# A change to a kernel

A Trainium2 kernel in raw Bass. Each change is traced through the code before it is run; then its result is given, and at the end why.

## The kernel

This version passes the check below. Parts that the changes do not touch are left out, as marked.

~~~python
# ... lines 1 to 3 stand in the diff
F32 = mybir.dt.float32
BF16 = mybir.dt.bfloat16
U32 = mybir.dt.uint32
ALU = mybir.AluOpType
ACT = mybir.ActivationFunctionType
AX = mybir.AxisListType
P = 128
EPS = 1e-5
BLOCKED = -float(2.0 ** 100)
def build(nc, t, out, stop=4):
    B, S, D = t["x"].shape
    _, T, C = t["ctx_768"].shape
    QT = S // P
    R = T - P
    STRIP = 32
    G4 = 4
    DH = 64
    H0 = t["L0_xattn_Wq"].shape[1] // DH
    H1 = t["L1_xattn_Wq"].shape[1] // DH
    E = t["L0_ffn_up_w"].shape[0]
    HS, DS = 16, 8
    XSCALE = float(DH) ** -0.5
    SSCALE = float(DS) ** -0.5
    EH = t["L1_ffn_W1"].shape[2]
    CHUNKS = [(c, min(P, G4 * T - c), list(range(c // T, (min(c + P, G4 * T) - 1) // T + 1)))
              for c in range(0, G4 * T, P)]
    BLOCKS = [(k, h) for k, (_, _, hs) in enumerate(CHUNKS) for h in hs]
    FIRST = [BLOCKS.index((k, hs[0])) for k, (_, _, hs) in enumerate(CHUNKS)]
    assert (B, S, D, DH, QT) == (2, 512, 128, 64, 4) and R <= STRIP and HS * DS == D and 2 * EH == P
    ctx = ExitStack()
    with ctx:
        def sb(name, shape, dt=F32):
            return ctx.enter_context(nc.sbuf_tensor(name, shape, dt))
        def sem(name):
            return ctx.enter_context(nc.semaphore(name))
# ... lines 39 to 49 left out
        OT_ = sb("OT", [P, (H0 // 2 + 1) * S])
        xh = sb("xh", [P, B, QT, D])
        xT = sb("xT", [P, B, S])
        ident = sb("ident", [P, P])
        identb = sb("identb", [P, P], BF16)
        rows = sb("rows", [16, P])
# ... lines 56 to 61 stand in the diff
        rstd = sb("rstd", [P, B, QT])
        v2 = sb("v2", [P, B, QT])
        r2 = sb("r2", [P, B, QT])
        ctxm = m.take(B * C).rearrange("p (b c) -> p b c", b=B)
        ctxr = m.take(B * C).rearrange("p (b c) -> p b c", b=B)[0:STRIP]
        ctxT = m.take(B * G4 * T).rearrange("p (b r k) -> p b r k", b=B, r=G4)
        masku = m.take(QT * T // 4, mybir.dt.uint8).rearrange("p (q k) -> p q k", q=QT)
        maskb = m.take(QT * T // 2, BF16).rearrange("p (q k) -> p q k", q=QT)
        Wqk = m.take(2 * D).rearrange("p (i d) -> p i d", i=2)
        maskf = OT_[:, 0:QT * T].rearrange("p (q k) -> p q k", q=QT)
        allow = sb("allow", [P, QT, 4])
        own = sb("own", [P, len(BLOCKS)])
        class Layer:
            pass
        xa = []
# ... lines 77 to 103 left out
        mx = sb("mx", [P, 2, QT, G4])
        nm = sb("nm", [P, 2, QT, G4])
# ... lines 106 to 117 left out
        ex = sb("ex", [P, B, QT, E])
# ... lines 119 to 153 left out
        W = {k: sem(f"ld_{k}") for k in ("x", "ctx", "rows", "mask", "Wq0", "Wk0", "Wv0", "Wo0", "bo", "gate",
                                         "upw", "dnw", "Wq1", "Wk1", "Wv1", "Wo1", "Wg", "Ws", "W1", "W2")}
        ident_ready = sem("ident_ready")
        consts = sem("consts")
# ... lines 158 to 160 left out
        nm_ready = sem("nm_ready")
# ... lines 162 to 166 left out
        mask_ready = sem("mask_ready")
        mp_ready = sem("mp_ready")
        lg_ready = sem("lg_ready")
        ex_ready = sem("ex_ready")
# ... lines 171 to 184 left out
        units = [[(b, g) for b in range(B) for g in range(H // G4)] for H in (H0, H1, HS)]
# ... lines 186 to 188 left out
        before = [0, len(units[0]), len(units[0]) + len(units[1])]
        def filled(eng, key):
            ring, buf, turn = at[key]
            eng.wait_ge(FULL[ring][buf], turn + 1)
            return RING[ring][buf]
        def freed(key):
            ring, buf, _ = at[key]
            return FREE[ring][buf]
        def taken(eng, key):
            eng.wait_ge(freed(key), at[key][2] + 1)
# ... lines 199 to 203 left out
        def _(pe):
            mm = nc.tensor.matmul
            tr = nc.tensor.transpose
            def claim(ring, key):
                buf, turn = uses[ring] % 2, uses[ring] // 2
                uses[ring] += 1
                assert key not in at, key
                at[key] = (ring, buf, turn)
                if turn:
                    pe.wait_ge(FREE[ring][buf], turn)
                return RING[ring][buf]
            def full(key):
                return FULL[at[key][0]][at[key][1]]
            def xt(stage, b):
                pe.wait_ge(xh_ready, stage * B + b + 1)
                ps = claim("C", ("xT", stage, b))
                for q in range(QT):
                    last = tr(ps[:, q * P:(q + 1) * P], xh[:, b, q, :], ident[:, :])
                last.then_inc(full(("xT", stage, b)), 1)
# ... lines 223 to 237 left out
            def weightsT(a):
                n = a.n
                pe.wait_ge(W[f"Wq{n}"], 16)
                for c0 in range(0, a.H // 2, 4):
# ... lines 242 to 244 left out
                    last.then_inc(full(("wqT", n, c0)), 1)
            def keysT(a):
                n = a.n
                pe.wait_ge(W[f"Wk{n}"], 16)
                pe.wait_ge(ctx_ready, 1)
                pe.wait_ge(ctx_pads, n + 1)
                for c in range(a.H // 2):
                    ps = claim("C", ("kT", n, c))
                    mm(ps[:, 0:B * T].rearrange("p (b k) -> p b k", b=B), a.Wk[:, c * P:(c + 1) * P],
                       ctxT[:, :, 0, :], start=True, stop=True).then_inc(full(("kT", n, c)), 1)
            def keys(a, h):
                n, c = a.n, h // 2
                taken(pe, ("wqT", n, c // 4 * 4))
                taken(pe, ("kT", n, c))
                if n == 0 and h == 0:
                    pe.wait_ge(kt_pads, 1)
# ... lines 261 to 301 stand in the diff
                        ps = claim("TTCTC"[k], ("pt", n, u, k))
                        for q in range(QT):
                            last = tr(ps[0:size, q * P:(q + 1) * P], Pq[:, q, c0:c0 + size], ident[:, :])
                        last.then_inc(full(("pt", n, u, k)), 1)
                def values(u, q):
                    b, g = uu[u]
                    if q == 0:
                        if n == 0 and u == 0:
                            pe.wait_ge(consts, 2)
# ... lines 311 to 320 left out
                    last.then_inc(full(("pv", n, u, q)), 1)
                def outT(u):
                    taken(pe, ("pv", n, u, QT - 1))
                    for c in range(2):
# ... lines 325 to 327 left out
                        last.then_inc(full(("oT", n, u, c)), 1)
                def project(u):
                    b, g = uu[u]
                    pe.wait_ge(W[f"Wo{n}"], 16)
                    taken(pe, ("oT", n, u, 1))
                    ps = claim("C", ("proj", n, b))
                    for q in range(QT):
                        for c in range(a.H // 2):
# ... lines 336 to 358 stand in the diff
                    weightsT(xa[1])
                    keysT(xa[1])
                outT(len(uu) - 1)
# ... lines 362 to 365 left out
            def ffn(n):
                for b in range(B):
                    xt(1 + 3 * n, b)
                    taken(pe, ("xT", 1 + 3 * n, b))
                    if n == 0:
                        taken(pe, "gateT")
                        pe.wait_ge(W["upw"], 32)
                    else:
                        pe.wait_ge(W["Wg"], 16)
                        pe.wait_ge(W["W1"], 16)
# ... lines 376 to 379 left out
                    last.then_inc(full(("gate", n, b)), 1)
                    ups = E + 1 if n == 0 else E // 2
                    for e in range(ups):
                        ps = claim("T", ("up", n, b, e))
# ... lines 384 to 390 stand in the diff
                    ps = claim("C", ("cT", n, b))
                    for q in range(QT):
                        last = tr(ps[0:3 * E, q * 64:(q + 1) * 64].bitcast(BF16),
                                  cparts[:, b, q, :, :].rearrange("p a e -> p (a e)"), identb[:, :])
                    last.then_inc(full(("cT", n, b)), 1)
                    if n == 0:
# ... lines 397 to 399 left out
                        last.then_inc(full(("combT", b)), 1)
                        if b == 0:
                            pe.wait_ge(consts, 3)
                def weights(b, e):
# ... lines 404 to 411 left out
                    last.then_inc(full(("cb", n, b, e)), 1)
                def downs(b, q):
# ... lines 414 to 430 left out
                    if q == QT - 1:
                        last.then_inc(full(("dn", n, b)), 1)
# ... lines 433 to 440 left out
                for q in range(QT):
                    downs(0, q)
# ... lines 443 to 448 stand in the diff
                pe.wait_ge(wqk_ready, 4)
                xt(3, b)
                taken(pe, ("xT", 3, b))
                for i in range(2):
                    ps = claim("C", ("qk", b, i))
                    mm(ps[:, :], Wqk[:, i, :], xT[:, b, :],
                       start=True, stop=True).then_inc(full(("qk", b, i)), 1)
# ... lines 456 to 459 left out
                last.then_inc(full(("vs", b)), 1)
            def self_attention():
# ... lines 462 to 484 left out
                def maxima(u):
                    pe.wait_ge(mp_ready, u + 1)
                    ps = claim("T", ("smT", u))
                    for q in range(QT):
                        last = tr(ps[0:8, q * 64:(q + 1) * 64].bitcast(BF16),
                                  mparts[:, u % 2, q, :, :].rearrange("p a h -> p (a h)"), identb[:, :])
                    last.then_inc(full(("smT", u)), 1)
# ... lines 492 to 516 left out
                for u in range(len(uu)):
# ... lines 518 to 521 left out
                    for kt in range(QT):
                        for j in range(G4):
                            h = G4 * g + j
                            ps = claim("T", ("sst", u, kt, j))
                            mm(ps[:, :], stackk[b][:, h, kt * P:(kt + 1) * P], stackq[b][:, h // 2, :],
                               start=True, stop=True).then_inc(full(("sst", u, kt, j)), 1)
# ... lines 528 to 545 left out
                row_project(B - 1)
            context()
            weightsT(xa[0])
# ... lines 549 to 555 stand in the diff
            cross(xa[1], ahead=AHEAD)
            self_attention()
            ffn(1)
        @block.scalar
        def _(act):
            A = nc.scalar
            cp = A.copy
            def xt(stage, b):
                ps = filled(act, ("xT", stage, b))
                if stage in (0, 3, 4):
                    c = {0: 0, 3: 2, 4: 4}[stage]
                    if (stage, b) == (0, 0):
                        taken(act, "cols")
                    A.activation(xT[:, b, :], ps[:, :], ACT.Identity, bias=cols[:, c + 1:c + 2],
                                 scale=cols[:, c:c + 1]).then_inc(freed(("xT", stage, b)), 1)
                else:
                    cp(xT[:, b, :], ps[:, :]).then_inc(freed(("xT", stage, b)), 1)
            def keysT(a):
                for c in range(0, a.H // 2, 2):
                    ps = filled(act, ("kT", a.n, c))
                    for i in range(2):
                        r = slice(DH * i, DH * (i + 1))
                        last = cp(a.KT[r, 2 * c + i, :, :].rearrange("p b k -> p (b k)"), ps[r, 0:B * T])
                    last.then_inc(freed(("kT", a.n, c)), 1)
            def keys(a, h):
# ... lines 581 to 599 stand in the diff
                act.wait_ge(vpads_ready, b + 1)
                cp(VS[b][:, :, :, 0:DS], ps[:, :].rearrange("p (q h d) -> p q h d", q=QT, h=HS))\
                    .then_inc(freed(("vs", b)), 1)
            def cross(a, ahead=None):
                n, uu = a.n, units[a.n]
                def outT(u):
                    b, g = uu[u]
                    for c in range(2):
                        ps = filled(act, ("oT", n, u, c))
                        cp(OT[:, 2 * g + c, :], ps[:, :]).then_inc(freed(("oT", n, u, c)), 1)
                def exponentials(u, q0, q1):
                    if u == len(uu):
                        return
                    if uu[u][1] == 0 and q0 == 0:
                        xt(2 * n, uu[u][0])
                    for q in range(q0, q1):
                        ps = filled(act, ("s", n, u, q))
                        act.wait_ge(nm_ready, QT * (n * len(units[0]) + u) + q + 1)
                        for j in range(G4):
                            c = 512 * (j // 2) + T * (j % 2)
# ... lines 620 to 626 stand in the diff
                        ps = filled(act, ("pt", n, u, k))
                        cp(PT[0:size, k, :], ps[0:size, :]).then_inc(freed(("pt", n, u, k)), 1)
                    exponentials(u + 1, 0, 2)
# ... lines 630 to 637 left out
                if n == 0:
                    for h in (0, 2):
                        keys(xa[1], h)
# ... lines 641 to 648 stand in the diff
                            A.activation(hidden(b)[:, e, :], ps[:, :], ACT.Silu, bias=cols[:, 6 + e:7 + e])\
                                .then_inc(freed(("up", n, b, e)), 1)
                        else:
# ... lines 652 to 658 stand in the diff
                    if n == 0:
                        ps = filled(act, ("combT", b))
                        cp(combT[:, b, :], ps[0:E, :]).then_inc(freed(("combT", b)), 1)
# ... lines 662 to 664 left out
            def self_attention():
                uu, G = units[2], HS // G4
                def maxima(u):
                    ps = filled(act, ("smT", u))
                    if u >= 2:
                        act.wait_ge(mrow_ready, 16 * 4 * (u - 1))
                    cp(mT[:, u % 2, :], ps[0:8, 0:256].bitcast(BF16)).then_inc(freed(("smT", u)), 1)
                def back(u):
                    ps = filled(act, ("spv", u))
                    cp(OS[:, u % 2, :], ps[:, :]).then_inc(freed(("spv", u)), 1)
                def row_outT(b):
                    ps = filled(act, ("onT", b))
                    cp(OT[:, b, :], ps[:, :]).then_inc(freed(("onT", b)), 1)
                maxima(0)
                self_in(1)
                for u in range(len(uu)):
# ... lines 681 to 683 left out
                    for kt in range(QT):
# ... lines 685 to 689 left out
                        for j in range(G4):
                            ps = filled(act, ("sst", u, kt, j))
                            A.activation(PT[:, 4 * kt + j, :], ps[:, :], ACT.Exp, scale=SSCALE)\
                                .then_inc(freed(("sst", u, kt, j)), 1)
# ... lines 694 to 699 left out
            act.dma_start(ctxm[:, :, :], t["ctx_768"][:, 0:P, :].rearrange("b k c -> k b c")).then_inc(W["ctx"], 16)
            act.dma_start(ctxr[0:R, :, :], t["ctx_768"][:, P:T, :].rearrange("b k c -> k b c")).then_inc(W["ctx"], 16)
            act.dma_start(xa[0].Wk[0:C, :], t["L0_xattn_Wkv"][:, 0:H0 * DH]).then_inc(W["Wk0"], 16)
            act.dma_start(xa[0].Wv[0:C, :], t["L0_xattn_Wkv"][:, H0 * DH:2 * H0 * DH]).then_inc(W["Wv0"], 16)
            ps = filled(act, "ctxT")
            rows_ = ps[0:C, 0:B * T].rearrange("c (b k) -> c b k", b=B)
            cp(ctxT[0:C, :, 0, :], rows_).then_inc(ctx_ready, 1)
            cp(ctxT[0:C, :, 1:G4, :], rows_.unsqueeze(2).broadcast_to([C, B, G4 - 1, T])).then_inc(freed("ctxT"), 1)
# ... lines 708 to 714 stand in the diff
            cp(gateT[:, :], ps[:, 0:E]).then_inc(freed("gateT"), 1)
            cross(xa[0])
            ffn(0)
# ... lines 718 to 721 left out
        def _(dve):
            V = nc.vector
            tt = V.tensor_tensor
            def seq(ins):
                link(dve, "dve", ins)
# ... lines 727 to 733 stand in the diff
                for q in range(QT):
                    ins = V.bn_aggr(mv[:, b, q, :], stats[:, b, q, :])
                ins.then_inc(stats_ready, 1)
            def normalise(stage, b):
                src = y if stage == 4 else x
                dve.wait_ge(rstd_ready, B * stage + b + 1)
                r = r2 if stage == 0 else rstd
                for q in range(QT):
                    dst = y if stage == 3 else xh
                    ins = V.tensor_scalar(dst[:, b, q, :], src[:, b, q, :], mv[:, b, q, 0:1], r[:, b, q:q + 1],
                                          ALU.subtract, ALU.mult)
                if stage == 3:
                    seq(ins)
                    ins = tt(xh[:, b, :, :], y[:, b, :, :],
                             r2[:, b, :].unsqueeze(2).broadcast_to([P, QT, D]), ALU.mult)
                ins.then_inc(xh_ready, 1)
            def norm(stage, b):
                statistics(stage, b)
                normalise(stage, b)
            def weightsT(a):
                for c0 in range(0, a.H // 2, 4):
                    ps = filled(dve, ("wqT", a.n, c0))
                    V.tensor_copy(a.WqT[:, c0:c0 + 4, :].rearrange("p c k -> p (c k)"), ps[:, :])\
                        .then_inc(freed(("wqT", a.n, c0)), 1)
            def keysT(a):
                for c in range(1, a.H // 2, 2):
                    ps = filled(dve, ("kT", a.n, c))
                    for i in range(2):
                        r = slice(DH * i, DH * (i + 1))
                        ins = V.tensor_copy(a.KT[r, 2 * c + i, :, :].rearrange("p b k -> p (b k)"), ps[r, 0:B * T])
                    ins.then_inc(freed(("kT", a.n, c)), 1)
            def keys(a, h):
# ... lines 766 to 782 stand in the diff
                seq(V.tensor_copy(hi, m))
                seq(tt(r, m, hi, ALU.subtract))
                V.tensor_copy(lo, r).then_inc(mp_ready, 1)
            def self_in(b):
                for i in range(2):
# ... lines 788 to 791 left out
                    V.tensor_copy(p1, ps[:, :]).then_inc(part_ready, 1)
                    dve.wait_ge(part_ready, 3 * (2 * b + i) + 1)
                    tt(qkr[:, i, :], ps[:, :], p1, ALU.subtract).then_inc(freed(("qk", b, i)), 1)
                    taken(dve, ("qk", b, i))
# ... lines 796 to 813 stand in the diff
                    z = rz[:, u % 2, q, :]
                    seq(V.reciprocal(z, v[:, :, DH]))
                    if n == 0:
                        seq(tt(z, z, allow[:, q, 2:3].broadcast_to([P, G4]), ALU.add))
                    tt(Ou[:, u % 2, q, :].rearrange("p (h d) -> p h d", h=G4), v[:, :, 0:DH],
                       z.unsqueeze(2).broadcast_to([P, G4, DH]), ALU.mult).then_inc(freed(("pv", n, u, q)), 1)
                def project(b):
                    dve.wait_ge(xb_ready, B * 2 * n + b + 1)
                    ps = filled(dve, ("proj", n, b))
                    row = x[:, b, :, :].rearrange("p q d -> p (q d)")
# ... lines 824 to 845 stand in the diff
                        normalise(2 * n + 1, uu[u - 1][0])
                if n == 0:
                    weightsT(xa[1])
# ... lines 849 to 853 left out
            def gate(n, b):
                l, e_, m, z = lg[:, b, :, :], ex[:, b, :, :], g1[:, b, :, 0:1], g1[:, b, :, 1:2]
                wide = [P, QT, E]
                ps = filled(dve, ("gate", n, b))
                V.tensor_copy(l.rearrange("p q e -> p (q e)"), ps[:, 0:QT * E]).then_inc(freed(("gate", n, b)), 1)
                taken(dve, ("gate", n, b))
                seq(V.tensor_reduce(g1[:, b, :, 0], l, AX.X, ALU.max))
                tt(e_, l, m.broadcast_to(wide), ALU.subtract).then_inc(lg_ready, 1)
                dve.wait_ge(ex_ready, B * n + b + 1)
                if n == 0:
                    seq(V.tensor_reduce(g1[:, b, :, 1], e_, AX.X, ALU.add))
                    seq(V.reciprocal(g1[:, b, :, 1], g1[:, b, :, 1]))
                    seq(tt(e_, e_, z.broadcast_to(wide), ALU.mult))
                    ranked = ex
                else:
                    ranked = lg
                for q in range(QT):
                    seq(V.max(top[:, b, q, :], ranked[:, b, q, :]))
                    seq(V.max_index(topi[:, b, q, :], top[:, b, q, :], ranked[:, b, q, :]))
                seq(V.tensor_copy(topf[:, b, :, :], topi[:, b, :, :]))
                if n == 0 and b == 0:
                    dve.wait_ge(consts, 3)
                for k in range(2):
                    ins = tt(oh[:, b, :, k, :], iota[:, :].unsqueeze(1).broadcast_to(wide),
                             topf[:, b, :, k:k + 1].broadcast_to(wide), ALU.is_equal)
                    seq(ins)
                seq(tt(oh[:, b, :, 0, :], oh[:, b, :, 0, :], oh[:, b, :, 1, :], ALU.add))
                c = comb[:, b, :, :]
                seq(tt(c, e_, oh[:, b, :, 0, :], ALU.mult))
                seq(V.tensor_reduce(g1[:, b, :, 2], c, AX.X, ALU.add))
                if n == 0:
                    seq(V.tensor_scalar(g1[:, b, :, 2], g1[:, b, :, 2], 1e-20, None, ALU.add))
                seq(V.reciprocal(g1[:, b, :, 3], g1[:, b, :, 2]))
                ins = tt(c, c, g1[:, b, :, 3:4].broadcast_to(wide), ALU.mult)
                seq(ins)
                p1, p2, p3 = (cparts[:, b, :, k, :] for k in range(3))
                r = cr[:, b, :, :]
                seq(V.tensor_copy(p1, c))
                seq(tt(r, c, p1, ALU.subtract))
                seq(V.tensor_copy(p2, r))
                tt(p3, r, p2, ALU.subtract).then_inc(cparts_ready, 1)
            def ffn(n):
# ... lines 896 to 898 left out
                for b in range(B):
                    for e in range(spread):
# ... lines 901 to 905 left out
                        tt(h, h, ps[:, :], ALU.mult).then_inc(freed(("cb", n, b, e)), 1)
                        if n == 0 and b == 0 and e % 4 == 3:
                            keys(xa[1], 5 + 2 * (e // 4))
                for b in range(B):
                    dve.wait_ge(xb_ready, B * (1 + 2 * n) + b + 1)
                    ps = filled(dve, ("dn", n, b))
                    row = x[:, b, :, :].rearrange("p q d -> p (q d)")
# ... lines 913 to 919 stand in the diff
                def maxima(count):
                    for _ in range(count):
                        u, k = next(pairs, (None, None))
                        if u is None:
                            return
                        ps = filled(dve, ("ss", u, k))
                        j = 2 * (k % 2)
                        V.tensor_reduce(mx[:, u % 2, k // 2, j:j + 2], ps[:, :].rearrange("p (i k) -> p i k", i=2),
                                        AX.X, ALU.max).then_inc(freed(("ss", u, k)), 1)
                        if k == 7:
                            taken(dve, ("ss", u, 7))
                            parts(u)
                def back(u):
# ... lines 933 to 937 left out
                    tt(On[:, :, G4 * g:G4 * (g + 1), :], v[:, :, :, 0:DS],
                       z.unsqueeze(3).broadcast_to([P, QT, G4, DS]), ALU.mult).then_inc(freed(("sO", u)), 1)
                def row_project(b):
                    ps = filled(dve, ("sproj", b))
                    row = y[:, b, :, :].rearrange("p q d -> p (q d)")
                    tt(row, ps[:, :], row, ALU.add).then_inc(freed(("sproj", b)), 1)
# ... lines 944 to 947 left out
                for u in range(len(uu)):
# ... lines 949 to 955 left out
                    maxima(3)
                back(len(uu) - 1)
                row_project(B - 1)
# ... lines 959 to 979 stand in the diff
            self_attention()
            ffn(1)
        @block.gpsimd
        def _(pool):
            G = nc.gpsimd
            def seq(ins):
                link(pool, "pool", ins)
# ... lines 987 to 993 left out
            seq(G.memset(ctxT[C:P, :, :, :], 0.0))
            seq(G.memset(xa[0].Wk[C:P, :], 0.0))
# ... lines 996 to 1001 stand in the diff
                for base, sign in ((c0 - T * h, 1), (T * (h + 1) - 1 - c0, -1)):
                    seq(G.affine_select(out=own[:, i:i + 1], in_=own[:, i:i + 1], compare_op=ALU.is_ge, fill=0.0,
                                        base=base, pattern=[[0, 1]], channel_multiplier=sign))
            G.memset(v2[:, :, :], 0.0).then_inc(consts, 1)
            pool.wait_ge(consts, 1)
# ... lines 1007 to 1009 left out
            ones(xa[0]).then_inc(consts, 1)
            pool.wait_ge(consts, 2)
            def norm(stage, b):
                pool.wait_ge(stats_ready, B * stage + b + 1)
                half = mhalf[:, 0:QT]
                twice = stage in (0, 3)
                seq(G.tensor_scalar(ve[:, b, :], mv[:, b, :, 1], EPS, None, ALU.add))
                ins = G.tensor_tensor(rstd[:, b, :], ve[:, b, :], half, ALU.pow)
                if twice:
                    seq(ins)
                    seq(G.tensor_tensor(v2[:, b, :], mv[:, b, :, 1], rstd[:, b, :], ALU.mult))
                    seq(G.tensor_tensor(v2[:, b, :], v2[:, b, :], rstd[:, b, :], ALU.mult))
                    seq(G.tensor_scalar(v2[:, b, :], v2[:, b, :], EPS, None, ALU.add))
                    ins = G.tensor_tensor(r2[:, b, :], v2[:, b, :], half, ALU.pow)
                    if stage == 0:
# ... lines 1025 to 1030 stand in the diff
                    pool.wait_ge(W["bo"], 48)
                o = x[:, b, :, :]
                G.tensor_tensor(o, o, bo[:, stage, :].unsqueeze(1).broadcast_to([P, QT, D]), ALU.add)\
                    .then_inc(xb_ready, 1)
            def expert_selections():
# ... lines 1036 to 1042 left out
                G.tensor_copy(iota[:, :], iotai[:, :]).then_inc(consts, 1)
                pool.wait_ge(consts, 3)
# ... lines 1045 to 1050 left out
            G.memset(xa[1].KT[0:DH, 1:H1:2, :, :], 0.0).then_inc(ctx_pads, 1)
# ... lines 1052 to 1056 left out
            pool.wait_ge(W["Ws"], 64)
            for i in range(2):
                for par in range(2):
                    G.tensor_copy(Wqk[:, i, 64 * par:64 * (par + 1)].rearrange("p (d c) -> p c d", d=DS),
# ... lines 1061 to 1070 stand in the diff
                for par in range(2):
                    r = slice(32 + 64 * par, 64 + 64 * par)
                    seq(G.memset(stackk[b][r, par:HS:2, :], -1.0))
# ... lines 1074 to 1083 left out
            seq(G.memset(VS[1][:, :, :, DS:STRIP], 0.0))
            G.memset(VS[1][:, :, :, DS:DS + 1], 1.0).then_inc(vpads_ready, 1)
            for b in range(B):
# ... lines 1087 to 1101 stand in the diff
                load(rows[i:i + 1, :], row(t[k]), "rows")
            load(rows[6:14, :], t["L0_ffn_up_b"], "rows")
            load(rows[14:15, :], row(t["L0_ffn_sh_up_b"]), "rows")
            load(gwr[:, :], t["L0_ffn_gate_w"], "gate")
# ... lines 1106 to 1181 left out
~~~

## The check

Each version is built for the chip and then run in the instruction-level simulator with its race detector on. The run must end, and the outputs must be finite and agree with the reference within bounds. A version can fail by a data race, a semaphore race, a deadlock, NaN or inf, wrong values, a read of memory that it has not written, or a refusal by the build. The simulator fills memory that was never written with NaN and refuses most reads of bytes that still belong to an earlier tile.

## Change 1, to the kernel above

~~~diff
--- before.py
+++ after.py
@@ -1,3 +1,4 @@
+import math
 from contextlib import ExitStack
 import concourse.bass as bass
 from concourse import mybir
@@ -56,6 +57,7 @@
         cols = sb("cols", [P, 16])
         bo = sb("bo", [P, 3, D])
         mhalf = sb("mhalf", [P, 16])
+        euler = sb("euler", [P, QT * E])
         stats = sb("stats", [P, B, QT, 6])
         mv = sb("mv", [P, B, QT, 2])
         ve = sb("ve", [P, B, QT])
@@ -261,41 +263,43 @@
                 ps = claim("T", ("kp", n, h))
                 mm(ps[:, 0:B * T], a.WqT[:, c, :], a.KT[:, h, :, :].rearrange("p b k -> p (b k)"),
                    start=True, stop=True).then_inc(full(("kp", n, h)), 1)
-            def context_values(a):
+            def context_values(a, b, ks):
                 n = a.n
-                pe.wait_ge(W[f"Wv{n}"], 16)
-                taken(pe, "ctxT")
+                if b == 0 and ks[0] == 0:
+                    pe.wait_ge(W[f"Wv{n}"], 16)
+                    taken(pe, "ctxT")
                 wv = a.Wv[:, :].rearrange("c (g j d) -> c g j d", j=G4, d=DH)
-                for b in range(B):
-                    for k, (c0, size, hs) in enumerate(CHUNKS):
-                        ps = claim("S", ("v", n, b, k))
-                        o = ps[0:size, 0:a.G * len(hs) * DH].rearrange("p (g j d) -> p g j d", g=a.G, d=DH)
-                        mm(o, ctxT[:, b, :, :].rearrange("c r k -> c (r k)")[:, c0:c0 + size],
-                           wv[:, :, hs[0]:hs[-1] + 1, :], start=True, stop=True).then_inc(full(("v", n, b, k)), 1)
+                for k in ks:
+                    c0, size, hs = CHUNKS[k]
+                    ps = claim("C", ("v", n, b, k))
+                    o = ps[0:size, 0:a.G * len(hs) * DH].rearrange("p (g j d) -> p g j d", g=a.G, d=DH)
+                    mm(o, ctxT[:, b, :, :].rearrange("c r k -> c (r k)")[:, c0:c0 + size],
+                       wv[:, :, hs[0]:hs[-1] + 1, :], start=True, stop=True).then_inc(full(("v", n, b, k)), 1)
+            def scores(a, u, q):
+                n, uu = a.n, units[a.n]
+                if u == len(uu):
+                    return
+                b, g = uu[u]
+                if q == 0:
+                    if n == 0 and u == 0:
+                        pe.wait_ge(mask_ready, 1)
+                    if g == 0:
+                        xt(2 * n, b)
+                        taken(pe, ("xT", 2 * n, b))
+                    taken(pe, ("kp", n, G4 * g + 2))
+                    taken(pe, ("kp", n, G4 * g + 3))
+                ps = claim("S", ("s", n, u, q))
+                for i in range(2):
+                    last = mm(ps[:, 512 * i:512 * i + 2 * T], xT[:, b, q * P:(q + 1) * P],
+                              a.KP[:, b, G4 * g + 2 * i:G4 * g + 2 * i + 2, :].rearrange("p h k -> p (h k)"),
+                              start=True, stop=(n == 1))
+                    if n == 0:
+                        last = mm(ps[:, 512 * i:512 * i + 2 * T].rearrange("p (j k) -> p j k", j=2),
+                                  identb[:, :], maskb[:, q, :].unsqueeze(1).broadcast_to([P, 2, T]),
+                                  start=False, stop=True)
+                last.then_inc(full(("s", n, u, q)), 1)
             def cross(a, ahead=None):
                 n, uu = a.n, units[a.n]
-                def scores(u, q):
-                    if u == len(uu):
-                        return
-                    b, g = uu[u]
-                    if q == 0:
-                        if n == 0 and u == 0:
-                            pe.wait_ge(mask_ready, 1)
-                        if g == 0:
-                            xt(2 * n, b)
-                            taken(pe, ("xT", 2 * n, b))
-                        taken(pe, ("kp", n, G4 * g + 2))
-                        taken(pe, ("kp", n, G4 * g + 3))
-                    ps = claim("S", ("s", n, u, q))
-                    for i in range(2):
-                        last = mm(ps[:, 512 * i:512 * i + 2 * T], xT[:, b, q * P:(q + 1) * P],
-                                  a.KP[:, b, G4 * g + 2 * i:G4 * g + 2 * i + 2, :].rearrange("p h k -> p (h k)"),
-                                  start=True, stop=(n == 1))
-                        if n == 0:
-                            last = mm(ps[:, 512 * i:512 * i + 2 * T].rearrange("p (j k) -> p j k", j=2),
-                                      identb[:, :], maskb[:, q, :].unsqueeze(1).broadcast_to([P, 2, T]),
-                                      start=False, stop=True)
-                    last.then_inc(full(("s", n, u, q)), 1)
                 def turn(u):
                     taken(pe, ("s", n, u, QT - 1))
                     for k, (c0, size, hs) in enumerate(CHUNKS):
@@ -336,23 +340,32 @@
                             last = mm(ps[:, q * D:(q + 1) * D], OT[:, c, q * P:(q + 1) * P], a.Wo[:, c, :],
                                       start=(c == 0), stop=(c == a.H // 2 - 1))
                     last.then_inc(full(("proj", n, b)), 1)
-                for q in range(QT):
-                    scores(0, q)
+                if n == 0:
+                    scores(a, 0, 0)
+                scores(a, 0, 1)
+                if n == 0:
+                    context_values(a, 0, (0, 1, 2, 3, 4))
+                scores(a, 0, 2)
+                if n == 0:
+                    context_values(a, 1, (0, 1))
+                scores(a, 0, 3)
+                if n == 0:
+                    context_values(a, 1, (2, 3, 4))
                 for u in range(len(uu)):
                     row_end = u and uu[u - 1][1] == a.G - 1
                     turn(u)
-                    scores(u + 1, 0)
-                    scores(u + 1, 1)
+                    scores(a, u + 1, 0)
+                    scores(a, u + 1, 1)
                     if u:
                         outT(u - 1)
                     if ahead == u:
                         self_in(0)
                     values(u, 0)
-                    scores(u + 1, 2)
+                    scores(a, u + 1, 2)
                     if row_end:
                         project(u - 1)
                     values(u, 1)
-                    scores(u + 1, 3)
+                    scores(a, u + 1, 3)
                     values(u, 2)
                     values(u, 3)
                 if n == 0:
@@ -384,7 +397,8 @@
                         w = upw[:, e, :] if n == 0 else W1[:, 2 * e:2 * e + 2, :].rearrange("p e h -> p (e h)")
                         mm(ps[:, :], w, xT[:, b, :], start=True, stop=True).then_inc(full(("up", n, b, e)), 1)
                 if n == 0:
-                    context_values(xa[1])
+                    for b in range(B):
+                        context_values(xa[1], b, (0, 1, 2, 3, 4))
                 spread = E if n == 0 else E // 2
                 def rows_(b):
                     pe.wait_ge(cparts_ready, B * n + b + 1)
@@ -443,6 +457,8 @@
                     for e in range(2 + q * (spread - 2) // QT, 2 + (q + 1) * (spread - 2) // QT):
                         weights(1, e)
                 for q in range(QT):
+                    if n == 0 and q == 2:
+                        scores(xa[1], 0, 0)
                     downs(1, q)
             def self_in(b):
                 pe.wait_ge(W["Ws"], 64)
@@ -549,7 +565,6 @@
             keysT(xa[0])
             for h in range(H0):
                 keys(xa[0], h)
-            context_values(xa[0])
             columns()
             cross(xa[0])
             ffn(0)
@@ -581,19 +596,16 @@
                 ps = filled(act, ("kp", a.n, h))
                 cp(a.KP[:, :, h, :], ps[:, 0:B * T].rearrange("p (b k) -> p b k", b=B))\
                     .then_inc(freed(("kp", a.n, h)), 1)
-            def context_values(a):
+            def context_values(a, b, ks):
                 n = a.n
-                if n == 0:
-                    act.wait_ge(consts, 1)
-                for b in range(B):
-                    for k in range(0, len(CHUNKS), 2 if n == 0 else 1):
-                        c0, size, hs = CHUNKS[k]
-                        ps = filled(act, ("v", n, b, k))
-                        v = ps[0:size, 0:a.G * len(hs) * DH].rearrange("p (g j d) -> p g j d", g=a.G, d=DH)
-                        for j in range(len(hs)):
-                            last = A.activation(a.VB[0:size, b, :, FIRST[k] + j, 0:DH], v[:, :, j, :], ACT.Copy,
-                                                scale=own[0:size, FIRST[k] + j:FIRST[k] + j + 1])
-                        last.then_inc(freed(("v", n, b, k)), 1)
+                for k in ks:
+                    c0, size, hs = CHUNKS[k]
+                    ps = filled(act, ("v", n, b, k))
+                    v = ps[0:size, 0:a.G * len(hs) * DH].rearrange("p (g j d) -> p g j d", g=a.G, d=DH)
+                    for j in range(len(hs)):
+                        last = A.activation(a.VB[0:size, b, :, FIRST[k] + j, 0:DH], v[:, :, j, :], ACT.Copy,
+                                            scale=own[0:size, FIRST[k] + j:FIRST[k] + j + 1])
+                    last.then_inc(freed(("v", n, b, k)), 1)
             def self_in(b):
                 xt(3, b)
                 ps = filled(act, ("vs", b))
@@ -620,7 +632,16 @@
                             last = A.activation(Pq[:, q, j * T:(j + 1) * T], ps[:, c:c + T], ACT.Exp,
                                                 bias=nm[:, u % 2, q, j:j + 1], scale=XSCALE)
                         last.then_inc(freed(("s", n, u, q)), 1)
-                exponentials(0, 0, QT)
+                exponentials(0, 0, 2)
+                if n == 0:
+                    act.wait_ge(consts, 1)
+                    context_values(a, 0, (0, 2, 4))
+                exponentials(0, 2, 3)
+                if n == 0:
+                    context_values(a, 1, (0,))
+                exponentials(0, 3, 4)
+                if n == 0:
+                    context_values(a, 1, (2, 4))
                 for u in range(len(uu)):
                     for k in range(0, len(CHUNKS), 2):
                         size = CHUNKS[k][1]
@@ -641,8 +662,6 @@
             def ffn(n):
                 for b in range(B):
                     xt(1 + 3 * n, b)
-                    act.wait_ge(lg_ready, B * n + b + 1)
-                    A.activation(ex[:, b, :, :], ex[:, b, :, :], ACT.Exp).then_inc(ex_ready, 1)
                     for e in range(E + 1 if n == 0 else E // 2):
                         ps = filled(act, ("up", n, b, e))
                         if n == 0:
@@ -652,7 +671,8 @@
                             A.activation(hidden(b)[:, e, :], ps[:, :], ACT.Relu)\
                                 .then_inc(freed(("up", n, b, e)), 1)
                 if n == 0:
-                    context_values(xa[1])
+                    for b in range(B):
+                        context_values(xa[1], b, (0, 1, 2, 3, 4))
                 for b in range(B):
                     ps = filled(act, ("cT", n, b))
                     cp(cT[:, b, :], ps[0:3 * E, 0:256].bitcast(BF16)).then_inc(freed(("cT", n, b)), 1)
@@ -708,7 +728,6 @@
             keysT(xa[0])
             for h in range(0, H0, 2):
                 keys(xa[0], h)
-            context_values(xa[0])
             ps = filled(act, "cols")
             cp(cols[:, 0:15], ps[:, 0:15]).then_inc(freed("cols"), 1)
             ps = filled(act, "gateT")
@@ -727,7 +746,7 @@
             def statistics(stage, b):
                 src = y if stage == 4 else x
                 if stage == 0:
-                    dve.wait_ge(W["x"], 16 * (b + 1))
+                    dve.wait_ge(W["x"], 16 * B)
                 for q in range(QT):
                     ins = V.bn_stats(stats[:, b, q, :], src[:, b, q, :])
                 seq(ins)
@@ -766,17 +785,15 @@
                 ps = filled(dve, ("kp", a.n, h))
                 V.tensor_copy(a.KP[:, :, h, :], ps[:, 0:B * T].rearrange("p (b k) -> p b k", b=B))\
                     .then_inc(freed(("kp", a.n, h)), 1)
-            def context_values(a):
-                dve.wait_ge(consts, 1)
-                for b in range(B):
-                    for k in range(1, len(CHUNKS), 2):
-                        c0, size, hs = CHUNKS[k]
-                        ps = filled(dve, ("v", a.n, b, k))
-                        v = ps[0:size, 0:a.G * len(hs) * DH].rearrange("p (g j d) -> p g j d", g=a.G, d=DH)
-                        for j in range(len(hs)):
-                            ins = V.tensor_scalar(a.VB[0:size, b, :, FIRST[k] + j, 0:DH], v[:, :, j, :],
-                                                  own[0:size, FIRST[k] + j:FIRST[k] + j + 1], None, ALU.mult)
-                        ins.then_inc(freed(("v", a.n, b, k)), 1)
+            def context_values(a, b, ks):
+                for k in ks:
+                    c0, size, hs = CHUNKS[k]
+                    ps = filled(dve, ("v", a.n, b, k))
+                    v = ps[0:size, 0:a.G * len(hs) * DH].rearrange("p (g j d) -> p g j d", g=a.G, d=DH)
+                    for j in range(len(hs)):
+                        ins = V.tensor_scalar(a.VB[0:size, b, :, FIRST[k] + j, 0:DH], v[:, :, j, :],
+                                              own[0:size, FIRST[k] + j:FIRST[k] + j + 1], None, ALU.mult)
+                    ins.then_inc(freed(("v", a.n, b, k)), 1)
             def parts(u):
                 m, r = mx[:, u % 2, :, :], mr[:, u % 2, :, :]
                 hi, lo = (mparts[:, u % 2, :, a, :] for a in range(2))
@@ -796,18 +813,19 @@
                     V.tensor_copy(p2, qkr[:, i, :]).then_inc(part_ready, 1)
                     dve.wait_ge(part_ready, 3 * (2 * b + i) + 2)
                     tt(p3, qkr[:, i, :], p2, ALU.subtract).then_inc(part_ready, 1)
+            def maxima(a, u, q0, q1):
+                n, uu = a.n, units[a.n]
+                if u == len(uu):
+                    return
+                for q in range(q0, q1):
+                    ps = filled(dve, ("s", n, u, q))
+                    seq(V.tensor_reduce(mx[:, u % 2, q, :],
+                                        ps[:, :].rearrange("p (i k) -> p i k", i=2)[:, :, 0:2 * T].rearrange(
+                                            "p i (j k) -> p i j k", j=2), AX.X, ALU.max))
+                    V.tensor_scalar(nm[:, u % 2, q, :], mx[:, u % 2, q, :], -XSCALE, None, ALU.mult)\
+                        .then_inc(nm_ready, 1)
             def cross(a, ahead=None):
                 n, uu = a.n, units[a.n]
-                def maxima(u, q0, q1):
-                    if u == len(uu):
-                        return
-                    for q in range(q0, q1):
-                        ps = filled(dve, ("s", n, u, q))
-                        seq(V.tensor_reduce(mx[:, u % 2, q, :],
-                                            ps[:, :].rearrange("p (i k) -> p i k", i=2)[:, :, 0:2 * T].rearrange(
-                                                "p i (j k) -> p i j k", j=2), AX.X, ALU.max))
-                        V.tensor_scalar(nm[:, u % 2, q, :], mx[:, u % 2, q, :], -XSCALE, None, ALU.mult)\
-                            .then_inc(nm_ready, 1)
                 def outputs(u, q):
                     ps = filled(dve, ("pv", n, u, q))
                     v = ps[:, 0:G4 * (DH + 1)].rearrange("p (h d) -> p h d", h=G4)
@@ -824,22 +842,37 @@
                     tt(row, ps[:, :], row, ALU.add).then_inc(freed(("proj", n, b)), 1)
                     taken(dve, ("proj", n, b))
                     statistics(2 * n + 1, b)
-                maxima(0, 0, QT)
+                if n == 0:
+                    maxima(a, 0, 0, 2)
+                    dve.wait_ge(consts, 1)
+                    context_values(a, 0, (1, 3))
+                    maxima(a, 0, 2, 3)
+                    context_values(a, 1, (1,))
+                    maxima(a, 0, 3, 4)
+                    context_values(a, 1, (3,))
+                    normalise(0, 1)
+                    seq(V.tensor_copy(maskf[:, :, :], masku[:, :, :]))
+                    seq(V.tensor_reduce(allow[:, :, 0], maskf[:, :, :], AX.X, ALU.add))
+                    seq(V.reciprocal(allow[:, :, 1], allow[:, :, 0]))
+                    seq(V.tensor_scalar(allow[:, :, 2], allow[:, :, 1], 0.0, None, ALU.mult))
+                else:
+                    maxima(a, 0, 1, QT)
+                    normalise(2, 1)
                 for u in range(len(uu)):
                     row_end = u and uu[u - 1][1] == a.G - 1
                     for k in range(1, len(CHUNKS), 2):
                         size = CHUNKS[k][1]
                         ps = filled(dve, ("pt", n, u, k))
                         V.tensor_copy(PT[0:size, k, :], ps[0:size, :]).then_inc(freed(("pt", n, u, k)), 1)
-                    maxima(u + 1, 0, 2)
+                    maxima(a, u + 1, 0, 2)
                     if ahead == u:
                         self_in(0)
                     outputs(u, 0)
-                    maxima(u + 1, 2, 3)
+                    maxima(a, u + 1, 2, 3)
                     if row_end:
                         project(uu[u - 1][0])
                     outputs(u, 1)
-                    maxima(u + 1, 3, 4)
+                    maxima(a, u + 1, 3, 4)
                     outputs(u, 2)
                     outputs(u, 3)
                     if row_end:
@@ -913,7 +946,10 @@
                     tt(row, row, ps[:, 0:S], ALU.add).then_inc(freed(("dn", n, b)), 1)
                     if n == 0:
                         taken(dve, ("dn", n, b))
-                        norm(2, b)
+                        statistics(2, b)
+                        if b == 0:
+                            normalise(2, b)
+                            maxima(xa[1], 0, 0, 1)
             def self_attention():
                 uu, G = units[2], HS // G4
                 pairs = iter([(u, k) for u in range(len(uu)) for k in range(8)])
@@ -959,21 +995,16 @@
             V.memset(xa[0].KT[DH:P, 0:H0:2, :, :], 0.0)
             V.memset(xa[0].KT[0:DH, 1:H0:2, :, :], 0.0).then_inc(kt_pads, 1)
             weightsT(xa[0])
-            statistics(0, 0)
-            statistics(0, 1)
             keysT(xa[0])
             for h in range(1, H0, 2):
                 keys(xa[0], h)
-            normalise(0, 0)
+                if h in (1, 5):
+                    statistics(0, h // 4)
+                if h == 11:
+                    normalise(0, 0)
             dve.wait_ge(W["mask"], 16)
             V.tensor_scalar(maskb[:, :, :], masku[:, :, :], -BLOCKED, BLOCKED, ALU.mult, ALU.add)\
                 .then_inc(mask_ready, 1)
-            context_values(xa[0])
-            normalise(0, 1)
-            seq(V.tensor_copy(maskf[:, :, :], masku[:, :, :]))
-            seq(V.tensor_reduce(allow[:, :, 0], maskf[:, :, :], AX.X, ALU.add))
-            seq(V.reciprocal(allow[:, :, 1], allow[:, :, 0]))
-            seq(V.tensor_scalar(allow[:, :, 2], allow[:, :, 1], 0.0, None, ALU.mult))
             cross(xa[0])
             ffn(0)
             cross(xa[1], ahead=AHEAD)
@@ -996,6 +1027,7 @@
             G.memset(xa[0].Wv[C:P, :], 0.0).then_inc(ctx_pads, 1)
             pool.wait_ge(ctx_pads, 1)
             seq(G.memset(mhalf[:, :], -0.5))
+            seq(G.memset(euler[:, :], math.e))
             seq(G.memset(own[:, :], 1.0))
             for i, (k, h) in enumerate(BLOCKS):
                 c0 = CHUNKS[k][0]
@@ -1025,6 +1057,11 @@
                         seq(ins)
                         ins = G.tensor_tensor(r2[:, b, :], r2[:, b, :], rstd[:, b, :], ALU.mult)
                 ins.then_inc(rstd_ready, 1)
+            def gate(n, b):
+                pool.wait_ge(lg_ready, B * n + b + 1)
+                o = ex[:, b, :, :].rearrange("p q e -> p (q e)")
+                G.tensor_tensor(o, euler[:, :], o, ALU.pow).then_inc(ex_ready, 1)
+                pool.wait_ge(ex_ready, B * n + b + 1)
             def add_bias(stage, b):
                 pool.wait_ge(xh_ready, B * stage + b + 1)
                 if stage == 0 and b == 0:
@@ -1061,10 +1098,14 @@
                                   Ws[:, i, :].rearrange("p (c par d) -> p par c d", par=2, d=DS)[:, par, :, :])\
                         .then_inc(wqk_ready, 1)
                     pool.wait_ge(wqk_ready, 2 * i + par + 1)
-            for stage in (1, 2):
-                for b in range(B):
-                    norm(stage, b)
-                    add_bias(stage, b)
+            for b in range(B):
+                norm(1, b)
+                add_bias(1, b)
+            for b in range(B):
+                gate(0, b)
+            for b in range(B):
+                norm(2, b)
+                add_bias(2, b)
             pool.wait_ge(xb_ready, 3 * B)
             for b in range(B):
                 seq(G.memset(stackk[b][:, :, :], 0.0))
@@ -1087,15 +1128,17 @@
                 norm(4, b)
                 pool.wait_ge(xh_ready, B * 4 + b + 1)
                 G.tensor_tensor(x[:, b, :, :], x[:, b, :, :], y[:, b, :, :], ALU.add).then_inc(xb_ready, 1)
+            for b in range(B):
+                gate(1, b)
         @block.sync
         def _(sp):
             def load(dst, src, name):
                 sp.dma_start(dst, src).then_inc(W[name], 16)
             def row(v):
                 return v.rearrange("(a d) -> a d", a=1)
+            load(xa[0].Wq[:, :], t["L0_xattn_Wq"], "Wq0")
             for b in range(B):
                 load(x[:, b, :, :], t["x"][b].rearrange("(q p) d -> p q d", p=P), "x")
-            load(xa[0].Wq[:, :], t["L0_xattn_Wq"], "Wq0")
             load(masku[:, :, :], t["mask_1x1xSxS2_bk0"][0, 0].rearrange("(q p) k -> p q k", p=P), "mask")
             for i, k in enumerate(("L0_xattn_ln_gamma", "L0_xattn_ln_beta", "L1_ffn_g1", "L1_ffn_b1",
                                    "L1_ffn_g2", "L1_ffn_b2")):
~~~

### Trace

1. Hunks in order.
   - `import math`; new `euler` [P, QT*E].
   - PE `context_values(a, b, ks)`: ring S becomes ring C. `scores` leaves `cross`.
   - PE `cross` interleaves scores and values for n = 0 and skips `scores(a,0,0)` for n = 1.
   - PE `ffn(0)` calls `context_values` per b, and issues `scores(xa[1],0,0)` before `downs(1,2)`. The early call in the main sequence goes.
   - ACT gets the same split; its Exp for the gate is removed.
   - DVE waits `W["x"]` at 32, splits `context_values`, lifts `maxima`, moves `normalise(0,1)`, the `allow` chain and `normalise(2,1)`, and puts statistics inside the key loop.
   - Pool gains the `euler` memset and `gate(n,b)`. SP loads Wq0 first.

2. Ring width. The S tiles span 1024 columns (`512*i`); a C tile holds the xT transposes, columns 0 to 511. A values output has `a.G*len(hs)*DH` columns. With T between 129 and 160, a 128-column chunk touches at most two heads, so the width is at most G*128. It was already one matmul starting at column 0, and the Trainium skill (PSUM) limits a matmul output to one bank of 512 fp32. The range therefore already fits the first bank, and C offers the same 512 columns.

3. Does ring C lock at the start of `cross(xa[0])`? PE order: xT(0,0) in C, s0 in S, s1 in S, v00..v04, s2, v10, v11, s3, v12, v13, v14. Call xT's buffer c.
   - v00 takes the other buffer; v01 takes c after ACT freed xT.
   - v02 waits for v00. ACT frees it after `exponentials(0,0,2)`, which needs s0, s1 and nm 1 and 2 from `maxima(a,0,0,2)`. All precede v00 on PE, or depend only on s0 and s1.
   - v03 waits for v01, freed by DVE after those maxima; v04 waits for v02 on ACT.
   - s2 takes S after ACT freed s0. v10 waits for v03 (DVE); v11 waits for v04 (ACT).
   - ACT then takes s2, v10, s3, v12, v14; DVE takes s2, v11, s3, v13. PE's v12 waits for v10, v13 for v11, v14 for v12.
   Each wait points to earlier work. `consts` ≥ 1 comes from Pool after `own`, independent of this. No cycle.

4. Are all VB parts written and ordered? ACT (0,2,4),(0),(2,4) and DVE (1,3),(1),(3) cover each k once for both b. ACT still ends on (1,4) and DVE on (1,3). The waits inside `values` are left out, but the keys and the last keys per engine are unchanged.

5. DVE start. `if h in (1, 5): statistics(0, h // 4)` gives b = 0 and 1; `h == 11` runs `normalise(0, 0)` only if H0 ≥ 12. H0 is not printed. `weightsT` fills WqT four chunks at a time from a 512-wide tile, which suits H0 = 8 or 16; at 8 the normalise would be lost and PE would hang on `xh_ready`. The printed lines do not settle H0, and nothing points to 8. The new x wait, `16 * B`, needs both loads complete, which agrees with the skill's warning on DMAs sharing a semaphore.

6. Can late `normalise(0,1)` block Pool? `add_bias(0,1)` waits for `xh_ready` 2. DVE reaches it after v13, needing only PE, ACT and `consts` 1. `consts` 2, needed by PE in `values(0,0)`, is incremented before Pool defines `norm`. PE wants xT(0,1) only at the first unit of row b = 1, after `pt` and `pv` that DVE serves later than its normalise. Closed.

7. `maskf` lies over `OT_[:, 0:QT*T]`. Does ACT overwrite it early? ACT's first OT copy follows PE `outT(0)`, which follows `taken(("pv",0,0,3))`. DVE signals that in `outputs(0,3)`, after the seq'd `tensor_reduce` of maskf. `allow` is also finished by seq before `outputs(0,0)`. masku is read later than before, but maskb in the same arena serves all of cross 0; arena layout beyond the printed takes is left out.

8. Early `scores(xa[1],0,0)`. PE has issued downs(1,0) and downs(1,1). It waits for `xh_ready` 5. DVE increments that after dn(0,0), `statistics(2,0)` and `rstd_ready` 5. Pool reaches norm(2,0) after gate(0,0) and gate(0,1), both finished before DVE's cb loop, so the chain advances. PE then claims C for xT(2,0); ACT copies it at `exponentials(0,0,2)` of cross 1, having left ffn(0), whose printed waits are xT, up, v, cT and combT, none on dn. `kp` 2 and 3 carry the keys of both engines.

9. DVE blocks in `maxima(xa[1],0,0,1)` on s(1,0,0), issued before PE downs(1,2). PE then completes dn(0,1), and DVE takes it next. In cross 1, PE issues q = 1, 2, 3 and DVE takes `maxima(a,0,1,QT)`: four in all, so the nm_ready targets `QT*(len(units[0])+0)+q+1` still match. Key ("s",1,0,0) is claimed once. `normalise(2,1)` precedes pt(1,0), hence PE's need for xT(2,1).

10. Memory of the early unit. xT[:,0,:] was last read by PE matmuls issued before the xT(2,0) transposes; the skill (TensorE) has matmuls complete in program order, so FULL covers them. mx and nm slot 0 were last used in cross 0, finished through s and pt. One question remains: ACT now writes `Pq` of unit 0 while PE may still read hidden(1) in downs(1,2) and downs(1,3). If `Pq` shared bytes with `hidden(1)`, that would be a race. Both definitions are left out, and no printed line overlaps them.

11. Pool `gate`. DVE writes `ex = l - max` and increments lg_ready; Pool waits B*n+b+1 and computes `pow(euler, o)` over QT*E elements, base first as in `ve` to the power `half`. Operands are fp32 in SBUF, legal for Pool, which may not touch PSUM. `euler` is memset on Pool under `seq` before `consts` 1. Exponents are ≤ 0 and the base is positive, so results stay in (0,1], the same function as Exp. DVE waits for ex_ready; Pool alone increments it now.

12. Pool order. norm(1,0..1) with add_bias waits for `xh_ready` 4, which PE ffn(0) also needs for b = 1; then gate(0,·), then norm(2,·). At the end norm(4,·), then gate(1,·). Stage 4 normalise calls are in left-out DVE lines after row_project; both rows logically precede ffn(1).

13. Values of layer 1 on ring C: PE issues ten after the ups, ACT takes ten after its ups and before cT, and PE's `rows_` claims C for cT afterwards. The orders match on both sides.

14. Weighing. No certain fault appears. The riskiest new access is the early layer 1 score with its `Pq` write beside downs(1,2) and downs(1,3); its semaphores close through `xh_ready` 5 and `taken(pe, ("xT", 2 * n, b))`, leaving only unseen aliasing, which would be a race. The unseen H0 is the second doubt. The forecast is a pass.

Verdict before the run: it passes the check (chance of passing: 77 in 100).

### Result

The version passed the check.

## Why change 1 passed

A near version failed with a semaphore race:

~~~text
SemaphoreRace: DVE (I-3460) waits for semaphore $112 ld_x >= 16, which can be met by SP (I-4932) (incremented it to 16) and also by SP (I-4933) (incremented it to 32): on hardware the wait may pass after either.
~~~

From that version to this one:

~~~diff
--- before.py
+++ after.py
@@ -747,5 +747,5 @@
                 src = y if stage == 4 else x
                 if stage == 0:
-                    dve.wait_ge(W["x"], 16 * (b + 1))
+                    dve.wait_ge(W["x"], 16 * B)
                 for q in range(QT):
                     ins = V.bn_stats(stats[:, b, q, :], src[:, b, q, :])
@@ -1099,10 +1099,9 @@
                         .then_inc(wqk_ready, 1)
                     pool.wait_ge(wqk_ready, 2 * i + par + 1)
-            norm(1, 0)
-            add_bias(1, 0)
-            gate(0, 0)
-            norm(1, 1)
-            add_bias(1, 1)
-            gate(0, 1)
+            for b in range(B):
+                norm(1, b)
+                add_bias(1, b)
+            for b in range(B):
+                gate(0, b)
             for b in range(B):
                 norm(2, b)
@@ -1130,4 +1129,5 @@
                 pool.wait_ge(xh_ready, B * 4 + b + 1)
                 G.tensor_tensor(x[:, b, :, :], x[:, b, :, :], y[:, b, :, :], ALU.add).then_inc(xb_ready, 1)
+            for b in range(B):
                 gate(1, b)
         @block.sync
~~~

The weak place is the first wait on `x`. Both loads, `for b in range(B)`, increment `W["x"]` by 16 and both may be in flight. The near version waited with `dve.wait_ge(W["x"], 16 * (b + 1))`, and the message names that wait at b = 0: `ld_x >= 16` can be met by either of two SP increments, to 16 or to 32. The new line waits for `16 * B` = 32, the sum of both, so neither load can meet it alone. The rule comes from the message, and the Trainium skill on DMA agrees: two DMAs in flight should not share one semaphore for an intermediate wait.

The old wait also stood in the passing kernel. There both x loads preceded `load(xa[0].Wq[:, :], ...)` on SP, and `weightsT(xa[0])` on DVE, before any statistics, depends through PE on `W["Wq0"]` at 16. Likely the checker took that as ordering both x increments before the wait; the message does not say so. Moving the Wq load first removes that protection. The skill (DMA) states that completion is not FIFO per issuing engine: a later DMA on one SDMA engine says nothing about the other 15 engines of an earlier one on 16. Not run on a chip.

The trace in hindsight. The forecast was right. Step 5 decided it: it read the new wait as needing both loads and tied it to the shared semaphore. It did not see that moving the Wq load first exposes the old wait.

Step 6 is false in "needing only PE, ACT and `consts` 1": DVE's first scores also need Pool's `rstd_ready` 1, and `normalise(0, 1)` waits for 2. Both come from norms fed by `statistics` in the key loop, so no cycle results.

Step 5 guessed at H0; the pass settles that `h == 11` is reached, so H0 is at least 12. Steps 4, 7, 8, 10 and 12 leaned on left-out lines; the run reported no race or hang there, in the simulator only.

To carry over. When loads are reordered on a queue, look for every intermediate wait on a semaphore that several of them increment, and ask whether increments ordered before the wait already meet it or, if not, what orders each increment that the wait does not count after that wait or after the increments it counts; a wait for the full sum needs no such order.
